# A change to a kernel

A Trainium2 kernel in raw Bass. Each change is traced through the code before it is run; then its result is given, and at the end why.

## The inputs

From the reference program:

~~~python
kernel_name = 'mk_flamingo_gated_d1_seqx_r4_0c01fd'
~~~

The reference program's inputs, by name, type and shape:

~~~text
x: float32 [16, 128, 256]
ctx_1024: float32 [16, 128, 256]
g_xattn: float32 [1]
g_ffn: float32 [1]
L0_xattn_igate_w: float32 [8, 768]
L0_xattn_igate_b: float32 [8]
L0_xattn_fgate_w: float32 [8, 768]
L0_xattn_fgate_b: float32 [8]
L0_xattn_norm_w: float32 [256]
L0_ffn_rw1: float32 [256, 1024]
L0_ffn_rb1: float32 [1024]
L0_ffn_rw2: float32 [1024, 8]
L0_ffn_rb2: float32 [8]
L0_ffn_ew1: float32 [8, 256, 1024]
L0_ffn_eb1: float32 [8, 1024]
L0_ffn_ew2: float32 [8, 1024, 256]
L0_ffn_eb2: float32 [8, 256]
~~~

## The kernel

This version passes the check below. Parts that the changes do not touch are left out, as marked.

~~~python
from contextlib import ExitStack
import numpy as np
import concourse.bass as bass
from concourse import mybir
ALU = mybir.AluOpType
ACT = mybir.ActivationFunctionType
AXX = mybir.AxisListType.X
F32 = mybir.dt.float32
F32R = mybir.dt.float32r
BF16 = mybir.dt.bfloat16
I32 = mybir.dt.int32
U32 = mybir.dt.uint32
P = 128
NB, S, C = 16, 128, 256
NH, DH = 8, 32
N = NB * S
H = 1024
NE, TOPK, CAP = 8, 2, 1024
KC = C // P
KH = H // P
PAIRS = NB // 2
TILES = (N * TOPK + NE * (P - 1)) // P
SLOTS = NE * CAP
EMPTY_ROW = SLOTS
UB = 3
assert TILES % UB == 0 and NB % 4 == 0 and PAIRS == NE
EPS_LN, EPS_DEN = 1e-5, 1e-6
SCALE = float(DH) ** -0.5
NEG = -1.0e30
class Count:
    def __init__(self, sem):
        self.sem, self.n = sem, 0
    def inc(self, ins):
        ins.then_inc(self.sem, 1)
        self.n += 1
    def wait(self, eng):
        if self.n:
            eng.wait_ge(self.sem, self.n)
    def restart(self, eng):
        self.wait(eng)
        eng.sem_clear(self.sem)
        self.n = 0
def reached(eng, sem, value):
    if isinstance(value, int) and value <= 0:
        return
    eng.wait_ge(sem, value)
def flags(j):
    return dict(att=j < PAIRS, fin=1 <= j <= PAIRS, rt=2 <= j <= PAIRS + 1, ch=3 <= j <= PAIRS + 2,
                more=j + 1 < PAIRS)
BODIES = PAIRS + 3
FULL = (4, PAIRS)
GB = 4
def build(nc, x, ctx_in, g_x, g_f, wg, gb, norm_w, rw1, rb1t, rw2, rb2, ew1, eb1t, ew2, eb2,
          cst, tri_in, tokids, meta_init, out):
    def dram(name, shape, dt):
        return nc.dram_tensor(name, shape, dt, kind="Internal").ap()
# ... lines 57 to 59 left out
    with ExitStack() as stack:
        def sb(name, shape, dt=F32):
            return stack.enter_context(nc.sbuf_tensor(name, shape, dt))
        def sem(name):
            return stack.enter_context(nc.semaphore(name))
        ps = stack.enter_context(nc.psum_tensor("ps", [P, 8, 512], F32))
# ... lines 66 to 86 left out
        w1h = sb("w1h", [P, 2, KC, H], F32R)
        w1l = sb("w1l", [P, 2, KC, H], F32R)
        w2h = sb("w2h", [P, 2, KH, C], F32R)
        w2l = sb("w2l", [P, 2, KH, C], F32R)
# ... lines 91 to 137 left out
        before = sb("before", [P, 2, NE], BF16)
# ... lines 139 to 160 left out
        sched_e = sb("sched_e", [1, TILES], I32)
# ... lines 162 to 180 left out
        LGT = ps[0:NE, 7, 0:2 * P]
        LGX = ps[:, 7, 2 * P:4 * P].rearrange("p (b t) -> p b t", b=2)
        LG = LGX[:, :, 0:NE]
        PFX = ps[:, 4, 0:2 * NE].rearrange("p (b e) -> p b e", b=2)
        CNT = ps[:, 4, 0:NE]
        T4 = ps[:, 4, :].rearrange("p (c t) -> p c t", c=4)
        GTS = ps[:, 6, 0:NB * 16].rearrange("p (b n) -> p b n", b=NB)
        FC = ps[:, 5, 0:P]
        AT = ps[:, 4, 0:P]
        MT = ps[:, 7, 0:P]
        def RH(m):
            return ps[:, 5 + m % 2, 0:2 * P]
        def row_of(p, m):
            return pairs[:, bass.ds(p, 1), m, :].rearrange("p a c -> p (a c)")
        def ctx_of(p, u):
            return row_of(p, 2 + u)
        def qk_of(p, u):
            return pairs[:, bass.ds(p, 1), 4 + 2 * u:6 + 2 * u, :].rearrange("p a m c -> p (a m c)")
        def qk_chunk(g, c):
            return (pairs[:, 2 * g:2 * g + 2, 4:8, :]
                    .rearrange("p a (u k) (d t) -> p a u k d t", u=2, d=2)[:, :, :, c // 2, c % 2, :])
        HP = ps[:, 0:2, :]
        HT = ps[:, 2:4, :].rearrange("p b (m t) -> p (b m) t", m=4)
        YP = ps[:, 4, 0:C]
        XT = ps[:, 5, 0:KC * P].rearrange("p (c t) -> p c t", c=KC)
# ... lines 206 to 212 left out
        w1h_ready = sem("w1h_ready")
        w1l_ready = sem("w1l_ready")
        w2h_ready = sem("w2h_ready")
        w2l_ready = sem("w2l_ready")
# ... lines 217 to 273 left out
        sched_ready = sem("sched_ready")
# ... lines 275 to 296 left out
        N_CST, N_LATE = 6, 7
        block = stack.enter_context(nc.Block())
        def consts(eng):
            eng.wait_ge(cst_in, 16 * N_CST)
        def late_consts(eng):
            eng.wait_ge(late_in, 16 * N_LATE)
        def tile_code(eng, i):
            return eng.value_load(sched_code[0:1, bass.ds(i, 1)], min_val=0, max_val=3 * NE - 1)
        def load_weights(eng, e, place):
            for part, src in ((0, ew1), (1, ew2)):
                rows = w_raw[:, bass.ds(place, 1), part, :].rearrange("p a n -> p (a n)")
                n = (KC, KH)[part]
                eng.dma_start(rows.rearrange("p (k n) -> p k n", k=n),
                              src[bass.ds(e, 1), :, :].rearrange("a (k p) n -> p (a k) n", p=P)).then_inc(raw_in, 16)
        def raw_weights(place, part):
            return w_raw[:, bass.ds(place, 1), part, :].rearrange("p a n -> p (a n)")
        def split_weights(w, place):
            return w[:, bass.ds(place, 1), :, :].rearrange("p a k n -> p (a k n)")
        def pool_waits(pool, step, *conditions):
            step.wait(pool)
            for sm_, v in conditions:
                reached(pool, sm_, v)
            step.inc(pool.tensor_tensor(spare[:], half[:, 0:1], half[:, 0:1], ALU.add))
            pool.wait_ge(setup_pool, 4)
            for sm_, v in conditions:
                reached(pool, sm_, v)
        @block.sync
        def _(sp):
            def load_group(g):
                for p in (2 * g, 2 * g + 1):
                    for src, m, s in ((ctx_in, 2, ctx_in_s[g]), (x, 0, x_in[g])):
                        sp.dma_start(pairs[:, p, m:m + 2, :],
                                     src[2 * p:2 * p + 2, :, :].rearrange("b p c -> p b c")).then_inc(s, 16)
# ... lines 330 to 346 left out
            def load_qk(b, p, u):
                sp.dma_start(qk[:, u, :, :].rearrange("p c t -> p (c t)"), qk_of(p, u)).then_inc(qk_in[u], 16)
            def load_m(b, u):
                sp.dma_start(m_bc[:, u, :],
                             m_dram[bass.ds(b, 1), :].rearrange("a n -> (a n)").partition_broadcast(P)
                             ).then_inc(m_bc_in[u], 16)
# ... lines 353 to 360 left out
            def body(j, f):
                if f["more"]:
                    for u in range(2):
                        sp.wait_ge(arg_ready, 2 * j + u + 1)
                        load_m(2 * j + 2 + u, u)
                        sp.wait_ge(s_done, 2 * j + u + 1)
                        load_qk(2 * j + 2 + u, j + 1, u)
                if f["fin"]:
                    p = j - 1
                    sp.wait_ge(xf_ready, p + 1)
                    sp.dma_start(out[bass.ds(p * 2 * P, 2 * P), :].rearrange("(b p) c -> p b c", p=P),
                                 xr[:]).then_inc(rows_out, 16)
                    sp.dma_start(xf_tab[bass.ds(p * 2 * P, 2 * P), :].rearrange("(b p) c -> p b c", p=P),
                                 xf[:]).then_inc(rows_out, 16)
                    if isinstance(p, int) and p in (1, PAIRS - 2):
                        if p > 1:
                            sp.wait_ge(raw_in, 32)
                        load_weights(sp, int(p > 1), int(p > 1))
            run_bodies(sp, body)
            sp.dma_start(b2.rearrange("p e c -> p (e c)"),
                         eb2.rearrange("e c -> (e c)").partition_broadcast(P)).then_inc(b2_in, 16)
            sp.wait_ge(slots_sent, 16 * 4 * PAIRS)
            sp.dma_start(meta_g[:, 0, :], meta_tab[0:P, :]).then_inc(metag_in[0], 16)
            sp.wait_ge(sched_ready, 1)
            def load_meta(i, u, dst, s):
                row = sp.value_load(sched_row[0:1, bass.ds(i, 1)], min_val=0, max_val=SLOTS)
                return row, lambda: sp.dma_start(dst[:, u, :], meta_tab[bass.ds(row, P), :]).then_inc(s, 16)
            def for_gather(i, u, j):
                _, load = load_meta(i, u, meta_g, metag_in[u])
                reached(sp, gathered[u], 16 * j)
                load()
            def for_scatter(i, u, j):
                _, load = load_meta(i, u, meta_s, metas_in[u])
                reached(sp, scattered[u], 16 * j)
                load()
            def tile_body(j, last):
                for u in range(UB):
                    if not (last and u >= UB - 2):
                        for_gather(UB * j + u + 2, (u + 2) % UB, j + (u + 2) // UB)
                    for_scatter(UB * j + u, u, j)
            for_gather(1, 1, 0)
            tile_body(0, False)
            with sp.Fori(1, TILES // UB - 1) as j:
                tile_body(j, False)
            tile_body(TILES // UB - 1, True)
            for u in range(UB):
                sp.wait_ge(scattered[u], 16 * (TILES // UB))
                sp.wait_ge(metas_in[u], 16 * (TILES // UB))
            sp.wait_ge(rows_out, 32 * PAIRS)
        @block.tensor
        def _(pe):
            def transposes_T(g, c):
                if c < 2:
                    pe.wait_ge(xn_ready, GB * (g + 1))
                else:
                    pe.wait_ge(ctx_in_s[g], 32)
                reached(pe, qkT_ready, 4 * (g - 1) + (c + 2) % 4 + 1)
                for u in range(GB):
                    src = xn[:, u, :] if c < 2 else pairs[:, 2 * g + u // 2, 2 + u % 2, :]
                    ins = pe.transpose(ps[:, c, u * P:(u + 1) * P], src[:, c % 2 * P:(c % 2 + 1) * P], ident[:])
                ins.then_inc(t_done, 1)
            def gates(g):
                reached(pe, gT_ready, g - 1)
                for n, c in enumerate((2, 3, 0, 1)):
                    pe.wait_ge(qkT_ready, 4 * g + n + 1)
                    ins = pe.matmul(ps[0:16, 4 + g % 2, :], w_gc[:, c, :], qk_chunk(g, c),
                                    start=(n == 0), stop=(n == 3))
                ins.then_inc(gates_done, 1)
            def gates_back(g):
                pe.wait_ge(gT_ready, g + 1)
                for u in range(GB):
                    ins = pe.transpose(GTS[:, GB * g + u, :], gT[:, g, u * P:(u + 1) * P], ident[0:16, 0:16])
                return ins
            def scores(b, p, u):
                pe.wait_ge(qk_in[u], 16 * (p + 1))
                reached(pe, o_ready, b)
                for g in range(2):
                    for r in range(4):
                        rows = slice(DH * r, DH * (r + 1))
                        ins = pe.matmul(S4[:, r, g * P:(g + 1) * P], qk[rows, u, 2 + g, :], qk[rows, u, g, :],
                                        start=True, stop=True, tile_position=(DH * r, 0))
                ins.then_inc(s_done, 1)
            def pv(b, u):
                pe.wait_ge(c_ready, b + 1)
                pe.wait_ge(v33_ready, b + 1)
                for h in range(NH):
                    hh = (h % 4) * 2 + h // 4
                    ins = pe.matmul(O4[:, h // 4, h % 4, :], c_sb[:, hh * P:(hh + 1) * P], v33[:, u, h, :],
                                    start=True, stop=True)
                ins.then_inc(pv_done, 1)
            def router_T(p):
                pe.wait_ge(xf_ready, p + 1)
                reached(pe, pfx_read, p - 1)
                for b in range(2):
                    for c in range(2):
                        ins = pe.transpose(T4[:, 2 * c + b, :], xf[:, b, c * P:(c + 1) * P], ident[:])
                ins.then_inc(xf_t_done, 1)
            def router_hidden(p, m):
                pe.wait_ge(xfTl_ready, p + 1)
                reached(pe, rh_ready, KH * p + m - 1)
                terms = [(w, t, k) for w, t in ((rw1h, xfTh), (rw1h, xfTl), (rw1l, xfTh)) for k in range(KC)]
                for n, (w, t, k) in enumerate(terms):
                    ins = pe.matmul(RH(m), w[:, k, m * P:(m + 1) * P], t[:, k, :],
                                    start=(n == 0), stop=(n == len(terms) - 1))
                ins.then_inc(rh_done, 1)
            def router_logits(p, half_of):
                if half_of == 0:
                    pe.wait_ge(rh_ready, KH * (p + 1))
                    reached(pe, mask_ready, p)
                for m in range(4 * half_of, 4 * half_of + 4):
                    ins = pe.matmul(LGT, rw2_sb[:, m, :], hbuf[:, m, :], start=(m == 0), stop=(m == KH - 1))
                if half_of:
                    ins.then_inc(lgT_done, 1)
            def logits_back(p):
                pe.wait_ge(lgT_ready, p + 1)
                for b in range(2):
                    ins = pe.transpose(LGX[:, b, :], lgT[:, b, :], ident[:])
                ins.then_inc(lg_done, 1)
            def prefix(p):
                pe.wait_ge(mask_ready, p + 1)
                for b in range(2):
                    pe.matmul(PFX[:, b, :], tri[:, 0, :], mask[:, b, :], start=True, stop=False)
                    ins = pe.matmul(PFX[:, b, :], tri[:, 1, :], before[:, b, :], start=False, stop=True)
                ins.then_inc(pfx_done, 1)
            def body(j, f):
                att, rt = f["att"], f["rt"]
                def hidden(*chunks):
                    if rt:
                        for m in chunks:
                            router_hidden(j - 2, m)
                if att:
                    scores(2 * j, j, 0)
                if f["ch"]:
                    router_logits(j - 3, 0)
                if rt:
                    router_T(j - 2)
                if f["ch"]:
                    router_logits(j - 3, 1)
                hidden(0)
                if f["ch"]:
                    logits_back(j - 3)
                hidden(1)
                if att:
                    pv(2 * j, 0)
                hidden(2, 3)
                if att:
                    scores(2 * j + 1, j, 1)
                hidden(4, 5)
                if att:
                    pv(2 * j + 1, 1)
                if f["ch"]:
                    prefix(j - 3)
                hidden(6, 7)
# ... lines 514 to 535 left out
            def x_transpose(i, u, j):
                pe.wait_ge(gathered[u], 16 * (j + 1))
                reached(pe, xTl_ready, i)
                for c in range(KC):
                    ins = pe.transpose(XT[:, c, :], xg[:, u, c * P:(c + 1) * P], ident[:])
                ins.then_inc(xt_done, 1)
            def layer1(i, code):
                pe.wait_ge(xTl_ready, i + 1)
                pe.wait_ge(w1l_ready, code % NE + 1)
                reached(pe, h_act, i)
                reached(pe, h_dve, i)
                terms = [(t, w, k) for t, w in ((xTh, w1h), (xTh, w1l), (xTl, w1h)) for k in range(KC)]
                for n in range(2):
                    for q, (t, w, k) in enumerate(terms):
                        ins = pe.matmul(HP[:, n, :], t[:, k, :],
                                        w[:, bass.ds(code % 2, 1), k, n * 512:(n + 1) * 512].rearrange("p a n -> p (a n)"),
                                        start=(q == 0), stop=(q == len(terms) - 1))
                ins.then_inc(l1_done, 1)
            def h_transpose(i):
                pe.wait_ge(h_act, i + 1)
                pe.wait_ge(h_dve, i + 1)
                reached(pe, hpre_ready, 2 * i)
                for m in range(KH):
                    ins = pe.transpose(HT[:, m, :], h_sb[:, m * P:(m + 1) * P], ident[:])
                ins.then_inc(ht_done, 1)
            def layer2(i, code):
                pe.wait_ge(w2l_ready, code % NE + 1)
                reached(pe, yb_ready, i)
                for m in range(KH):
                    if m % 4 == 0:
                        pe.wait_ge(hTl_ready, 2 * i + m // 4 + 1)
                    for t, w in ((hTh, w2h), (hTh, w2l), (hTl, w2h)):
                        first, last = m == 0 and (t, w) == (hTh, w2h), m == KH - 1 and t is hTl
                        ins = pe.matmul(YP, t[:, m, :],
                                        w[:, bass.ds(code % 2, 1), m, :].rearrange("p a n -> p (a n)"),
                                        start=first, stop=last)
                ins.then_inc(l2_done, 1)
            def tile_body(j, first, last):
                for u in range(UB):
                    i = UB * j + u
                    before_code = None if first and u == 0 else tile_code(pe, i - 1)
                    next_code = None if last and u == UB - 1 else tile_code(pe, i + 1)
                    if next_code is not None:
                        x_transpose(i + 1, (u + 1) % UB, j + (u + 1) // UB)
                    if before_code is not None:
                        layer2(i - 1, before_code)
                    h_transpose(i)
                    if next_code is not None:
                        layer1(i + 1, next_code)
            x_transpose(0, 0, 0)
            layer1(0, 0)
            pe.wait_ge(sched_ready, 1)
            tile_body(0, True, False)
            with pe.Fori(1, TILES // UB - 1) as j:
                tile_body(j, False, False)
            tile_body(TILES // UB - 1, False, True)
            layer2(TILES - 1, tile_code(pe, TILES - 1))
        @block.vector
        def _(ve):
            chain = Count(dve_step)
            def link(ins):
                chain.inc(ins)
                chain.wait(ve)
            def both(first, second):
                chain.inc(first)
                link(second)
            def norm_group(g):
                ve.wait_ge(x_in[g], 32)
                def x_of(u):
                    return pairs[:, 2 * g + u // 2, u % 2, :]
# ... lines 606 to 610 left out
                chain.wait(ve)
                ve.tensor_scalar(vare[:], mv[:, :, 1], EPS_LN, None, ALU.add).then_inc(var_x, 1)
                ve.wait_ge(rstd_x, g + 1)
                reached(ve, t_done, 4 * g)
                for u in range(GB):
                    ve.tensor_scalar(xn[:, u, :], x_of(u), mv[:, u, 0:1],
                                     rstd[:, u:u + 1], ALU.subtract, ALU.mult).then_inc(xn_ready, 1)
                if g:
                    copy_gates(g - 1)
            def copy_gates(g):
                ve.wait_ge(gates_done, g + 1)
                ve.tensor_copy(gT[:, g, :], ps[0:16, 4 + g % 2, :]).then_inc(gT_ready, 1)
            def gate_curves():
# ... lines 624 to 629 left out
                ve.wait_ge(lp_ready, 1)
                ve.scalar_tensor_tensor(lf[:], f_raw, 0.0, lp[:], ALU.min, ALU.subtract).then_inc(lf_ready, 1)
                ve.wait_ge(f_done, 1)
                link(ve.tensor_copy(fcum[:], FC))
                ve.tensor_tensor(a_sb[:], gts[:, :, 0:8], fcum[:].rearrange("p (b h) -> p b h", b=NB),
                                 ALU.subtract).then_inc(a_ready, 1)
                ve.wait_ge(at_done, 1)
                ve.tensor_tensor_scan(m_sb[:], zeros[:, 0:P], AT, -3.0e38, ALU.add, ALU.max).then_inc(m_ready, 1)
                ve.wait_ge(mt_done, 1)
                ve.tensor_tensor(fm[:].rearrange("p b h -> p (b h)"), fcum[:], MT, ALU.add).then_inc(fm_ready, 1)
                ve.wait_ge(nm_ready, 1)
                ve.tensor_scalar(nm[:], nm[:], EPS_DEN, None, ALU.add).then_inc(nme_ready, 1)
            def decay_arg(b, u, loads):
                ve.wait_ge(m_bc_in[u], loads)
                reached(ve, c_ready, b - 1)
                ve.tensor_tensor(d_sb[:, u, :].rearrange("p (h s) -> p h s", h=NH),
                                 a_sb[:, bass.ds(b, 1), :].rearrange("p a h -> p (a h)").unsqueeze(2)
                                 .broadcast_to([P, NH, S]),
                                 m_bc[:, u, :].rearrange("p (h s) -> p h s", h=NH),
                                 ALU.subtract).then_inc(arg_ready, 1)
            def weigh(b, u):
                ve.wait_ge(s_done, b + 1)
                ve.wait_ge(d_ready, b + 1)
                reached(ve, pv_done, b)
                ve.scalar_tensor_tensor(c_sb[:].rearrange("p (r n) -> p r n", r=4), S4, SCALE,
                                        d_sb[:, u, :].rearrange("p (r n) -> p r n", r=4),
                                        ALU.mult, ALU.mult).then_inc(c_ready, 1)
            o_pair = o_sb[:].rearrange("p b h d -> p (b h) d")
            def over_d(a):
                return a.unsqueeze(2).broadcast_to([P, 16, DH])
            def rest_of_xfT(p):
                ve.wait_ge(xfT_ready, p + 1)
                ve.tensor_tensor(xfTl.rearrange("p k t -> p (k t)"), ps[:, 4, :],
                                 xfTh.rearrange("p k t -> p (k t)").bitcast(F32), ALU.subtract).then_inc(xfTl_ready, 1)
            def rest_of_weights(part, e, place):
                wh, wl, h_ready, l_ready = ((w1h, w1l, w1h_ready, w1l_ready), (w2h, w2l, w2h_ready, w2l_ready))[part]
                ve.wait_ge(h_ready, e + 1)
                ve.tensor_tensor(split_weights(wl, place), raw_weights(place, part),
                                 split_weights(wh, place).bitcast(F32), ALU.subtract).then_inc(l_ready, 1)
            def normalise(p):
                ve.wait_ge(o_ready, 2 * (p + 1))
                rowsum = o_pair[:, :, DH]
                link(ve.scalar_tensor_tensor(nrm[:], rowsum, -1.0, rowsum, ALU.mult, ALU.max))
                link(ve.scalar_tensor_tensor(nrm[:], nrm[:], EPS_DEN,
                                             nm[:, bass.ds(2 * p, 2), :].rearrange("p b h -> p (b h)"),
                                             ALU.add, ALU.max))
                link(ve.reciprocal(den[:], nrm[:]))
                ve.tensor_tensor(hv[:], o_pair[:, :, 0:DH], over_d(den[:]), ALU.mult).then_inc(o_used, 1)
            def center(p):
                ve.wait_ge(o_used, p + 1)
                link(ve.tensor_reduce(sm[:], hv[:], AXX, ALU.add))
                link(ve.scalar_tensor_tensor(hc[:], over_d(sm[:]), -1.0 / DH, hv[:], ALU.mult, ALU.add))
                link(ve.tensor_tensor(hv[:], hc[:], hc[:], ALU.mult))
            def head_var(p):
                link(ve.tensor_reduce(vs[:], hv[:], AXX, ALU.add))
                ve.tensor_scalar(vh[:], vs[:], 1.0 / DH, EPS_LN, ALU.mult, ALU.add).then_inc(var_h, 1)
            def scale_heads(p):
                ve.wait_ge(rstd_h, p + 1)
                ve.tensor_tensor(hn[:], hc[:], over_d(rs[:]), ALU.mult).then_inc(hn_ready, 1)
            def residual(p):
                ve.wait_ge(hn_ready, p + 1)
                reached(ve, rows_out, 32 * p)
                link(ve.tensor_tensor(xr[:], hn[:].rearrange("p (b h) d -> p b (h d)", b=2),
                                      normg[:].unsqueeze(1).broadcast_to([P, 2, C]), ALU.mult))
                ve.tensor_tensor(xr[:], xr[:], pairs[:, bass.ds(p, 1), 0:2, :].rearrange("p a b c -> p (a b) c"),
                                 ALU.add).then_inc(xr_ready, 1)
            def res_var(p):
                ve.wait_ge(xr_ready, p + 1)
                both(ve.bn_stats(stats[:, 0, :], xr[:, 0, :]), ve.bn_stats(stats[:, 1, :], xr[:, 1, :]))
                both(ve.bn_aggr(mv[:, 0, :], stats[:, 0, :]), ve.bn_aggr(mv[:, 1, :], stats[:, 1, :]))
                ve.tensor_scalar(vare[:, 0:2], mv[:, 0:2, 1], EPS_LN, None, ALU.add).then_inc(var_r, 1)
            def norm_res(p):
                ve.wait_ge(rstd_r, p + 1)
                reached(ve, rows_out, 32 * p)
                reached(ve, xf_t_done, p)
                link(ve.tensor_scalar(xf[:, 0, :], xr[:, 0, :], mv[:, 0, 0:1], rstd[:, 0:1], ALU.subtract, ALU.mult))
                ve.tensor_scalar(xf[:, 1, :], xr[:, 1, :], mv[:, 1, 0:1], rstd[:, 1:2],
                                 ALU.subtract, ALU.mult).then_inc(xf_ready, 1)
            def choose(p):
                ve.wait_ge(lg_done, p + 1)
                link(ve.tensor_copy(lg[:], LG))
                both(ve.max(mx[:, 0, :], lg[:, 0, :]), ve.max(mx[:, 1, :], lg[:, 1, :]))
                both(ve.max_index(mi[:, 0, :], mx[:, 0, :], lg[:, 0, :]),
                     ve.max_index(mi[:, 1, :], mx[:, 1, :], lg[:, 1, :]))
                reached(ve, ee_ready, p)
                ve.tensor_tensor(dd[:], mx[:, :, 1:2], mx[:, :, 0:1], ALU.subtract).then_inc(diff_ready, 1)
            def mark(p):
                link(ve.tensor_copy(mif[:], mi[:, :, 0:2]))
                link(ve.tensor_tensor(oh[:], iota_e[:].unsqueeze(1).unsqueeze(1).broadcast_to([P, 2, 2, NE]),
                                      mif[:].unsqueeze(3).broadcast_to([P, 2, 2, NE]), ALU.is_equal))
                link(ve.tensor_tensor(mask[:], oh[:, :, 0, :], oh[:, :, 1, :], ALU.add))
                ve.tensor_tensor(before[:, 1, :], before[:, 0, :], mask[:, 0, :], ALU.add).then_inc(mask_ready, 1)
            def shares(p):
                ve.wait_ge(ee_ready, p + 1)
                link(ve.tensor_scalar(s1[:], ee[:], 1.0, None, ALU.add))
                link(ve.reciprocal(pr[:, :, 0:1], s1[:]))
                link(ve.tensor_tensor(pr[:, :, 1:2], ee[:], pr[:, :, 0:1], ALU.mult))
            def place(p):
                ve.wait_ge(pfx_done, p + 1)
                link(ve.tensor_tensor(pm[:], oh[:], PFX.unsqueeze(2).broadcast_to([P, 2, 2, NE]), ALU.mult))
                link(ve.tensor_reduce(pos[:], pm[:], AXX, ALU.add))
                link(ve.tensor_scalar(over[:], pos[:], float(CAP), float(4 * SLOTS), ALU.is_ge, ALU.mult))
                link(ve.scalar_tensor_tensor(slot[:], mif[:], float(CAP), pos[:], ALU.mult, ALU.add))
                reached(ve, slots_sent, 64 * p)
                link(ve.tensor_tensor(slot_i[:].rearrange("p (b k) -> p b k", b=2), slot[:], over[:], ALU.add))
                link(ve.tensor_copy(meta[:].rearrange("p (b k) a -> p b k a", b=2)[:, :, :, 0],
                                    tok_sb[:, bass.ds(2 * p, 2)].unsqueeze(2).broadcast_to([P, 2, 2])))
                link(ve.tensor_scalar(meta[:].bitcast(F32)[:, :, 1:2].rearrange("p (b k) a -> p b (k a)", b=2),
                                      pr[:], tg[:, 1:2], None, ALU.mult))
                ve.tensor_tensor(before[:, 0, :], before[:, 1, :], mask[:, 1, :], ALU.add).then_inc(slots_ready, 1)
                ve.wait_ge(slots_ready, p + 1)
                ve.tensor_copy(s1[:, 0, :], s1[:, 1, :]).then_inc(pfx_read, 1)
            def body(j, f):
                if f["rt"]:
                    rest_of_xfT(j - 2)
                if f["att"]:
                    weigh(2 * j, 0)
                if f["fin"]:
                    normalise(j - 1)
                if f["att"]:
                    decay_arg(2 * j + 1, 1, 16 * (j + 1))
                if f["fin"]:
                    center(j - 1)
                    head_var(j - 1)
                if f["ch"]:
                    choose(j - 3)
                    mark(j - 3)
                if f["att"]:
                    weigh(2 * j + 1, 1)
                if f["fin"]:
                    scale_heads(j - 1)
                    residual(j - 1)
                if f["more"]:
                    decay_arg(2 * j + 2, 0, 16 * (j + 2))
                if f["fin"]:
                    res_var(j - 1)
                if f["ch"]:
                    shares(j - 3)
                if f["fin"]:
                    norm_res(j - 1)
                if f["ch"]:
                    place(j - 3)
                if isinstance(j, int) and j == PAIRS + 1:
                    rest_of_weights(0, 0, 0)
                    rest_of_weights(1, 0, 0)
            consts(ve)
            ve.wait_ge(setup_pool, 5)
            for c in range(2):
                link(ve.tensor_copy(w_gc[:, c, :], w_gate[:, c, :]))
            ve.wait_ge(tanh_ready, 1)
            link(ve.tensor_scalar(normg[:], norm_sb[:], tg[:, 0:1], None, ALU.mult))
            ve.tensor_tensor(w_gc[:, 2:4, :], w_gate[:, 2:4, :], w_gate[:, 4:6, :], ALU.add).then_inc(setup_dve, 1)
            chain.restart(ve)
            for g in range(NB // GB):
                norm_group(g)
            chain.restart(ve)
            copy_gates(NB // GB - 1)
            gate_curves()
            late_consts(ve)
            ve.wait_ge(rw1h_ready, 1)
            ve.tensor_tensor(rw1l.rearrange("p k h -> p (k h)"), hbuf[:].rearrange("p m t -> p (m t)"),
                             rw1h.rearrange("p k h -> p (k h)").bitcast(F32), ALU.subtract).then_inc(rw1l_ready, 1)
            ve.wait_ge(nme_ready, 1)
            decay_arg(0, 0, 16)
# ... lines 794 to 800 left out
            link(ve.tensor_tensor_scan(end[:], ones_r[:], nblk[:], 0.0, ALU.mult, ALU.add))
            link(ve.tensor_tensor(start[:], end[:], nblk[:], ALU.subtract))
            link(ve.scalar_tensor_tensor(base[:], start[:], -float(P), exp_row[:], ALU.mult, ALU.add))
            def over_e(a):
                return a.unsqueeze(1).broadcast_to([1, TILES, NE])
            ti = tile_id[:].unsqueeze(2).broadcast_to([1, TILES, NE])
            link(ve.tensor_tensor(ge, ti, over_e(end[:]), ALU.is_ge))
            link(ve.tensor_tensor(gs, ti, over_e(start[:]), ALU.is_ge))
            link(ve.tensor_tensor(inr, gs, ge, ALU.subtract))
            link(ve.tensor_reduce(eidx[:], ge, AXX, ALU.add))
            link(ve.tensor_tensor(ge, ti, over_e(start[:]), ALU.is_equal))
# ... lines 812 to 818 left out
            link(ve.tensor_tensor(sched_row[:], rsum[:], emp[:], ALU.add))
            link(ve.tensor_scalar(eidx[:], eidx[:], float(NE - 1), None, ALU.min))
            link(ve.tensor_copy(sched_e[:], eidx[:]))
            ve.scalar_tensor_tensor(sched_code[:], after1[:], float(NE), eidx[:],
                                    ALU.mult, ALU.add).then_inc(sched_ready, 1)
            ve.wait_ge(sched_ready, 1)
            def copy_h(i):
                ve.wait_ge(l1_done, i + 1)
                reached(ve, ht_done, i)
                ve.tensor_copy(h_sb[:, 512:1024], HP[:, 1, :]).then_inc(h_dve, 1)
            def rest_of_x(i):
                ve.wait_ge(xT_ready, i + 1)
                ve.tensor_tensor(xTl[:].rearrange("p k t -> p (k t)"), ps[:, 5, 0:KC * P],
                                 xTh[:].rearrange("p k t -> p (k t)").bitcast(F32), ALU.subtract).then_inc(xTl_ready, 1)
            def bias_h(i, e):
                for q in range(2):
                    if q == 0:
                        ve.wait_ge(ht_done, i + 1)
                    ms = slice(4 * q, 4 * q + 4)
                    ve.tensor_tensor(hpre[:, ms, :], HT[:, ms, :],
                                     b1[:, bass.ds(e, 1), ms].rearrange("p a m -> p (a m)").unsqueeze(2)
                                     .broadcast_to([P, 4, P]), ALU.add).then_inc(hpre_ready, 1)
            def rest_of_h(i):
                for q in range(2):
                    ve.wait_ge(hT_ready, 2 * i + q + 1)
                    ms = slice(4 * q, 4 * q + 4)
                    ve.scalar_tensor_tensor(hTl[:, ms, :], hpre[:, ms, :], 0.0, hTh[:, ms, :].bitcast(F32),
                                            ALU.max, ALU.subtract).then_inc(hTl_ready, 1)
            def bias_y(i, e):
                ve.wait_ge(l2_done, i + 1)
                reached(ve, y_ready, i)
                ve.tensor_tensor(yb, YP, b2[:, bass.ds(e, 1), :].rearrange("p a c -> p (a c)"),
                                 ALU.add).then_inc(yb_ready, 1)
            def tile_body(j, first, last):
                before_code = None if first else tile_code(ve, UB * j - 1)
                for u in range(UB):
                    i = UB * j + u
                    code = tile_code(ve, i)
                    e = code % NE
                    copy_h(i)
                    if not (last and u == UB - 1):
                        rest_of_x(i + 1)
                    with ve.If(code >= NE):
                        rest_of_weights(0, e + 1, (e + 1) % 2)
                    if before_code is not None:
                        bias_y(i - 1, before_code % NE)
                    bias_h(i, e)
                    rest_of_h(i)
                    with ve.If(code >= NE):
                        rest_of_weights(1, e + 1, (e + 1) % 2)
                    before_code = code
            ve.wait_ge(b2_in, 16)
            rest_of_x(0)
            tile_body(0, True, False)
            with ve.Fori(1, TILES // UB - 1) as j:
                tile_body(j, False, False)
            tile_body(TILES // UB - 1, False, True)
            bias_y(TILES - 1, tile_code(ve, TILES - 1) % NE)
        @block.scalar
        def _(act):
            def copy_T(g, c, n):
                act.wait_ge(t_done, 4 * g + n + 1)
                act.activation(qk_chunk(g, c), ps[:, c, :].rearrange("p (a u t) -> p a u t", a=2, u=2),
                               ACT.Copy).then_inc(qkT_ready, 1)
            def decay(b, u):
                act.wait_ge(masked, b + 1)
                act.activation(d_sb[:, u, :], d_sb[:, u, :], ACT.Exp).then_inc(d_ready, 1)
            def copy_v(b, p, u):
                reached(act, pv_done, b - 1)
                act.activation(v33[:, u, :, 0:DH], ctx_of(p, u).rearrange("p (h d) -> p h d", h=NH),
                               ACT.Copy).then_inc(v33_ready, 1)
            def copy_o(b, p, u):
                act.wait_ge(pv_done, b + 1)
                reached(act, o_used, p)
                act.activation(o_sb[:, u, :, :].rearrange("p (g h) d -> p g (h d)", g=2), O2,
                               ACT.Copy).then_inc(o_ready, 1)
            def copy_xfT(p):
                act.wait_ge(xf_t_done, p + 1)
                reached(act, rh_done, KH * p)
                act.activation(xfTh.rearrange("p k t -> p (k t)"), ps[:, 4, :], ACT.Copy).then_inc(xfT_ready, 1)
            def copy_lgT(p):
                act.wait_ge(lgT_done, p + 1)
                reached(act, lg_done, p)
                act.activation(lgT[0:NE].rearrange("p b t -> p (b t)"), LGT, ACT.Identity,
                               bias=rb2_sb[:, 0:1]).then_inc(lgT_ready, 1)
            def relu(p, m):
                act.wait_ge(rh_done, KH * p + m + 1)
                reached(act, lgT_done, p)
                act.activation(hbuf[:, m, :], RH(m), ACT.Relu, bias=rb1_sb[:, m:m + 1]).then_inc(rh_ready, 1)
            def split_off(part, place):
                w, ready = ((w1h, w1h_ready), (w2h, w2h_ready))[part]
                act.activation(split_weights(w, place), raw_weights(place, part), ACT.Copy).then_inc(ready, 1)
            def gate_exp(p):
                act.wait_ge(diff_ready, p + 1)
                act.activation(ee[:], dd[:], ACT.Exp).then_inc(ee_ready, 1)
            def body(j, f):
                att, rt = f["att"], f["rt"]
                def relus(*chunks):
                    if rt:
                        for m in chunks:
                            relu(j - 2, m)
                if att:
                    decay(2 * j, 0)
                    copy_v(2 * j, j, 0)
                if rt:
                    copy_xfT(j - 2)
                if f["ch"]:
                    copy_lgT(j - 3)
                relus(0, 1)
                if att:
                    decay(2 * j + 1, 1)
                    copy_v(2 * j + 1, j, 1)
                    copy_o(2 * j, j, 0)
                relus(2, 3)
                if f["ch"]:
                    gate_exp(j - 3)
                relus(4, 5)
                if att:
                    copy_o(2 * j + 1, j, 1)
                relus(6, 7)
                if isinstance(j, int) and j == PAIRS:
                    act.wait_ge(raw_in, 32)
                    split_off(0, 0)
                    split_off(1, 0)
# ... lines 943 to 960 left out
            def copy_x(i):
                act.wait_ge(xt_done, i + 1)
                reached(act, l1_done, i)
                act.activation(xTh[:].rearrange("p k t -> p (k t)"), ps[:, 5, 0:KC * P], ACT.Copy).then_inc(xT_ready, 1)
            def copy_h(i):
                act.wait_ge(l1_done, i + 1)
                reached(act, ht_done, i)
                act.activation(h_sb[:, 0:512], HP[:, 0, :], ACT.Copy).then_inc(h_act, 1)
            def relu_h(i):
                for q in range(2):
                    act.wait_ge(hpre_ready, 2 * i + q + 1)
                    if q == 0:
                        reached(act, l2_done, i)
                    ms = slice(4 * q, 4 * q + 4)
                    act.activation(hTh[:, ms, :], hpre[:, ms, :], ACT.Relu).then_inc(hT_ready, 1)
            def gate_y(i, u, j):
                act.wait_ge(yb_ready, i + 1)
                act.wait_ge(metas_in[u], 16 * (j + 1))
                act.activation(y[:, u, :], yb, ACT.Copy,
                               scale=meta_s[:, u, 1:2].bitcast(F32)).then_inc(y_ready, 1)
            def tile_body(j, first, last):
                for u in range(UB):
                    i = UB * j + u
                    code = tile_code(act, i)
                    e = code % NE
                    copy_h(i)
                    if not (last and u == UB - 1):
                        copy_x(i + 1)
                    with act.If(code >= NE):
                        act.wait_ge(raw_in, 32 * (e + 2))
                        split_off(0, (e + 1) % 2)
                    with act.If(code >= 2 * NE):
                        low_e = act.value_load(sched_e[0:1, bass.ds(i, 1)], min_val=0, max_val=NE - 3)
                        act.wait_ge(w1l_ready, e + 1)
                        act.wait_ge(w2l_ready, e + 1)
                        load_weights(act, low_e + 2, low_e % 2)
                    if not (first and u == 0):
                        gate_y(i - 1, (u - 1) % UB, j if u else j - 1)
                    relu_h(i)
                    with act.If(code >= NE):
                        split_off(1, (e + 1) % 2)
            copy_x(0)
            act.wait_ge(sched_ready, 1)
            tile_body(0, True, False)
            with act.Fori(1, TILES // UB - 1) as j:
                tile_body(j, False, False)
            tile_body(TILES // UB - 1, False, True)
            gate_y(TILES - 1, UB - 1, TILES // UB - 1)
        @block.gpsimd
        def _(pool):
            pool.memset(v33[:], 1.0).then_inc(setup_pool, 1)
            pool.memset(zeros[:], 0.0).then_inc(setup_pool, 1)
            pool.memset(lgT[:], 0.0).then_inc(setup_pool, 1)
            pool.memset(before[:], 0.0).then_inc(setup_pool, 1)
            step = Count(pool_step)
            def power(dst, src, n, var_sem, rstd_sem, value):
                pool.wait_ge(var_sem, value)
                pool.tensor_tensor(dst[:, 0:n], src[:, 0:n], half[:, 0:n], ALU.pow).then_inc(rstd_sem, 1)
            def causal(b, u):
                pool_waits(pool, step, (arg_ready, b + 1))
                pool.affine_select(out=d_sb[:, u, :].rearrange("p (h s) -> p h s", h=NH),
                                   in_=d_sb[:, u, :].rearrange("p (h s) -> p h s", h=NH),
                                   pattern=[[0, NH], [1, S]], compare_op=ALU.is_ge, fill=NEG,
                                   base=0, channel_multiplier=-1).then_inc(masked, 1)
            def send_slots(p):
                pool_waits(pool, step, (slots_ready, p + 1))
                for q in range(4):
                    pool.indirect_dma_start(
                        meta_tab, bass.IndirectOffsetOnAxis(slot_i[:].bitcast(U32)[:, q:q + 1], 0),
                        meta[:, q, :], None, bounds_check=SLOTS - 1, oob_is_err=False).then_inc(slots_sent, 16)
            def body(j, f):
                if f["att"]:
                    causal(2 * j + 1, 1)
                if f["fin"]:
                    power(rs, vh, 16, var_h, rstd_h, j)
                if f["more"]:
                    causal(2 * j + 2, 0)
                if f["fin"]:
                    power(rstd, vare, 2, var_r, rstd_r, j)
                if f["ch"]:
                    send_slots(j - 3)
            pool.memset(half[:], -0.5).then_inc(setup_pool, 1)
            pool.wait_ge(setup_pool, 5)
            for g in range(NB // GB):
                power(rstd, vare, GB, var_x, rstd_x, g + 1)
            pool.wait_ge(setup_dve, 1)
            pool.wait_ge(tables_init, 48)
            causal(0, 0)
            run_bodies(pool, body, step)
            pool.wait_ge(slots_sent, 16 * 4 * (NB // 2))
            pool.wait_ge(rows_out, 32 * PAIRS)
            def gather(i, u, j):
                pool_waits(pool, step, (metag_in[u], 16 * (j + 1)), (xt_done, i - 2))
                pool.indirect_dma_start(xg[:, u, :], None, xf_tab,
                                        bass.IndirectOffsetOnAxis(meta_g[:, u, 0:1].bitcast(U32), 0),
                                        bounds_check=N + P - 1, oob_is_err=True).then_inc(gathered[u], 16)
            def scatter(i, u, j):
                v, jj = (u - 1) % UB, (j if u else j - 1)
                pool_waits(pool, step, (y_ready, i + 1), (scattered[v], 16 * (jj + 1)))
                pool.indirect_dma_start(out, bass.IndirectOffsetOnAxis(meta_s[:, u, 0:1].bitcast(U32), 0),
                                        y[:, u, :], None, bounds_check=N + P - 1, oob_is_err=True,
                                        compute_op=ALU.add).then_inc(scattered[u], 16)
            def tile_body(j, first, last):
                for u in range(UB):
                    i = UB * j + u
                    if not (last and u >= UB - 2):
                        gather(i + 2, (u + 2) % UB, j + (u + 2) // UB)
                    if not (first and u == 0):
                        scatter(i - 1, (u - 1) % UB, j if u else j - 1)
                step.restart(pool)
            gather(0, 0, 0)
            gather(1, 1, 0)
            step.restart(pool)
            tile_body(0, True, False)
            with pool.Fori(1, TILES // UB - 1) as j:
                tile_body(j, False, False)
            tile_body(TILES // UB - 1, False, True)
            scatter(TILES - 1, UB - 1, TILES // UB - 1)
def run_bodies(eng, body, steps=None):
    lo, hi = FULL
    def run(j, f):
        body(j, f)
        if steps:
            steps.restart(eng)
    if steps:
        steps.restart(eng)
    for j in range(lo):
        run(j, flags(j))
    full = flags(lo)
    with eng.Fori(lo, hi - 1) as j:
        run(j, full)
    for j in range(hi - 1, BODIES):
        run(j, flags(j))
_INS = ["x", "ctx_1024", "g_xattn", "g_ffn", "wg", "gb", "L0_xattn_norm_w", "L0_ffn_rw1", "rb1t",
        "L0_ffn_rw2", "L0_ffn_rb2", "L0_ffn_ew1", "eb1t", "L0_ffn_ew2", "L0_ffn_eb2",
        "cst", "tri", "tokids", "meta_init"]
def kernel(**inputs):
# ... lines 1098 to 1106 left out
    a["gb"] = _np.concatenate([a["L0_xattn_igate_b"][order], a["L0_xattn_fgate_b"][order]])
    a["rb1t"] = a["L0_ffn_rb1"].reshape(KH, P).T
    a["eb1t"] = a["L0_ffn_eb1"].reshape(NE, KH, P).transpose(2, 0, 1)
    cst = _np.zeros((P, 320), _np.float32)
    cst[:, 0:P] = _np.eye(P)
# ... lines 1112 to 1120 left out
    a["tri"] = tri.astype(ml_dtypes.bfloat16)
    a["tokids"] = (_np.arange(NB)[None, :] * P + _np.arange(P)[:, None]).astype(_np.int32)
    meta_init = _np.zeros((SLOTS + P, 2), _np.int32)
    meta_init[:, 0] = N + _np.arange(SLOTS + P) % P
# ... lines 1125 to 1127 left out
    for name in _INS:
        v = _np.ascontiguousarray(a[name])
        arrays[f"in_{name}_dram"] = v
        args.append(nc.dram_tensor(f"in_{name}_dram", v.shape, _mybir.dt.from_np(v.dtype), kind="ExternalInput").ap())
    out = nc.dram_tensor("out_0_dram", (N + P, C), _mybir.dt.float32, kind="ExternalOutput").ap()
# ... lines 1133 to 1136 left out
~~~

## The check

Each version is built for the chip and then run in the instruction-level simulator with its race detector on. The run must end, and the outputs must be finite and agree with the reference within bounds. A version can fail by a data race, a semaphore race, a deadlock, NaN or inf, wrong values, a read of memory that it has not written, or a refusal by the build. The simulator fills memory that was never written with NaN and refuses most reads of bytes that still belong to an earlier tile.

## Change 1, to the kernel above

~~~diff
--- before.py
+++ after.py
@@ -559,7 +559,7 @@
                     ins = pe.transpose(HT[:, m, :], h_sb[:, m * P:(m + 1) * P], ident[:])
                 ins.then_inc(ht_done, 1)
             def layer2(i, code):
-                pe.wait_ge(w2l_ready, code % NE + 1)
+                pe.wait_ge(w2l_ready, 2 * (code % NE) + 2)
                 reached(pe, yb_ready, i)
                 for m in range(KH):
                     if m % 4 == 0:
@@ -661,11 +661,10 @@
                 ve.wait_ge(xfT_ready, p + 1)
                 ve.tensor_tensor(xfTl.rearrange("p k t -> p (k t)"), ps[:, 4, :],
                                  xfTh.rearrange("p k t -> p (k t)").bitcast(F32), ALU.subtract).then_inc(xfTl_ready, 1)
-            def rest_of_weights(part, e, place):
-                wh, wl, h_ready, l_ready = ((w1h, w1l, w1h_ready, w1l_ready), (w2h, w2l, w2h_ready, w2l_ready))[part]
-                ve.wait_ge(h_ready, e + 1)
-                ve.tensor_tensor(split_weights(wl, place), raw_weights(place, part),
-                                 split_weights(wh, place).bitcast(F32), ALU.subtract).then_inc(l_ready, 1)
+            def rest_of_w1(e, place):
+                ve.wait_ge(w1h_ready, e + 1)
+                ve.tensor_tensor(split_weights(w1l, place), raw_weights(place, 0),
+                                 split_weights(w1h, place).bitcast(F32), ALU.subtract).then_inc(w1l_ready, 1)
             def normalise(p):
                 ve.wait_ge(o_ready, 2 * (p + 1))
                 rowsum = o_pair[:, :, DH]
@@ -719,12 +718,11 @@
                                       mif[:].unsqueeze(3).broadcast_to([P, 2, 2, NE]), ALU.is_equal))
                 link(ve.tensor_tensor(mask[:], oh[:, :, 0, :], oh[:, :, 1, :], ALU.add))
                 ve.tensor_tensor(before[:, 1, :], before[:, 0, :], mask[:, 0, :], ALU.add).then_inc(mask_ready, 1)
-            def shares(p):
+            def place(p):
                 ve.wait_ge(ee_ready, p + 1)
                 link(ve.tensor_scalar(s1[:], ee[:], 1.0, None, ALU.add))
                 link(ve.reciprocal(pr[:, :, 0:1], s1[:]))
                 link(ve.tensor_tensor(pr[:, :, 1:2], ee[:], pr[:, :, 0:1], ALU.mult))
-            def place(p):
                 ve.wait_ge(pfx_done, p + 1)
                 link(ve.tensor_tensor(pm[:], oh[:], PFX.unsqueeze(2).broadcast_to([P, 2, 2, NE]), ALU.mult))
                 link(ve.tensor_reduce(pos[:], pm[:], AXX, ALU.add))
@@ -740,12 +738,12 @@
                 ve.wait_ge(slots_ready, p + 1)
                 ve.tensor_copy(s1[:, 0, :], s1[:, 1, :]).then_inc(pfx_read, 1)
             def body(j, f):
-                if f["rt"]:
-                    rest_of_xfT(j - 2)
                 if f["att"]:
                     weigh(2 * j, 0)
                 if f["fin"]:
                     normalise(j - 1)
+                if f["rt"]:
+                    rest_of_xfT(j - 2)
                 if f["att"]:
                     decay_arg(2 * j + 1, 1, 16 * (j + 1))
                 if f["fin"]:
@@ -764,14 +762,11 @@
                 if f["fin"]:
                     res_var(j - 1)
                 if f["ch"]:
-                    shares(j - 3)
+                    place(j - 3)
                 if f["fin"]:
                     norm_res(j - 1)
-                if f["ch"]:
-                    place(j - 3)
                 if isinstance(j, int) and j == PAIRS + 1:
-                    rest_of_weights(0, 0, 0)
-                    rest_of_weights(1, 0, 0)
+                    rest_of_w1(0, 0)
             consts(ve)
             ve.wait_ge(setup_pool, 5)
             for c in range(2):
@@ -858,14 +853,12 @@
                     copy_h(i)
                     if not (last and u == UB - 1):
                         rest_of_x(i + 1)
-                    with ve.If(code >= NE):
-                        rest_of_weights(0, e + 1, (e + 1) % 2)
                     if before_code is not None:
                         bias_y(i - 1, before_code % NE)
                     bias_h(i, e)
                     rest_of_h(i)
                     with ve.If(code >= NE):
-                        rest_of_weights(1, e + 1, (e + 1) % 2)
+                        rest_of_w1(e + 1, (e + 1) % 2)
                     before_code = code
             ve.wait_ge(b2_in, 16)
             rest_of_x(0)
@@ -989,16 +982,16 @@
                     with act.If(code >= NE):
                         act.wait_ge(raw_in, 32 * (e + 2))
                         split_off(0, (e + 1) % 2)
-                    with act.If(code >= 2 * NE):
-                        low_e = act.value_load(sched_e[0:1, bass.ds(i, 1)], min_val=0, max_val=NE - 3)
-                        act.wait_ge(w1l_ready, e + 1)
-                        act.wait_ge(w2l_ready, e + 1)
-                        load_weights(act, low_e + 2, low_e % 2)
                     if not (first and u == 0):
                         gate_y(i - 1, (u - 1) % UB, j if u else j - 1)
                     relu_h(i)
                     with act.If(code >= NE):
                         split_off(1, (e + 1) % 2)
+                    with act.If(code >= 2 * NE):
+                        low_e = act.value_load(sched_e[0:1, bass.ds(i, 1)], min_val=0, max_val=NE - 3)
+                        act.wait_ge(w1l_ready, e + 1)
+                        act.wait_ge(w2l_ready, 2 * e + 2)
+                        load_weights(act, low_e + 2, low_e % 2)
             copy_x(0)
             act.wait_ge(sched_ready, 1)
             tile_body(0, True, False)
@@ -1022,6 +1015,12 @@
                                    in_=d_sb[:, u, :].rearrange("p (h s) -> p h s", h=NH),
                                    pattern=[[0, NH], [1, S]], compare_op=ALU.is_ge, fill=NEG,
                                    base=0, channel_multiplier=-1).then_inc(masked, 1)
+            def rest_of_w2(e, place, q):
+                pool.wait_ge(w2h_ready, e + 1)
+                n = KH * C // 2
+                cols = slice(q * n, (q + 1) * n)
+                pool.tensor_tensor(split_weights(w2l, place)[:, cols], raw_weights(place, 1)[:, cols],
+                                   split_weights(w2h, place)[:, cols].bitcast(F32), ALU.subtract).then_inc(w2l_ready, 1)
             def send_slots(p):
                 pool_waits(pool, step, (slots_ready, p + 1))
                 for q in range(4):
@@ -1039,6 +1038,9 @@
                     power(rstd, vare, 2, var_r, rstd_r, j)
                 if f["ch"]:
                     send_slots(j - 3)
+                if isinstance(j, int) and j == PAIRS + 1:
+                    rest_of_w2(0, 0, 0)
+                    rest_of_w2(0, 0, 1)
             pool.memset(half[:], -0.5).then_inc(setup_pool, 1)
             pool.wait_ge(setup_pool, 5)
             for g in range(NB // GB):
@@ -1061,16 +1063,25 @@
                                         y[:, u, :], None, bounds_check=N + P - 1, oob_is_err=True,
                                         compute_op=ALU.add).then_inc(scattered[u], 16)
             def tile_body(j, first, last):
+                before_code = None if first else tile_code(pool, UB * j - 1)
                 for u in range(UB):
                     i = UB * j + u
+                    code = tile_code(pool, i)
                     if not (last and u >= UB - 2):
                         gather(i + 2, (u + 2) % UB, j + (u + 2) // UB)
+                    if before_code is not None:
+                        with pool.If(before_code >= NE):
+                            rest_of_w2(before_code % NE + 1, (before_code + 1) % 2, 1)
                     if not (first and u == 0):
                         scatter(i - 1, (u - 1) % UB, j if u else j - 1)
+                    with pool.If(code >= NE):
+                        rest_of_w2(code % NE + 1, (code + 1) % 2, 0)
+                    before_code = code
                 step.restart(pool)
             gather(0, 0, 0)
             gather(1, 1, 0)
             step.restart(pool)
+            pool.wait_ge(sched_ready, 1)
             tile_body(0, True, False)
             with pool.Fori(1, TILES // UB - 1) as j:
                 tile_body(j, False, False)
~~~

### Trace

1. The diff, in order.
 - PE `layer2`: threshold on `w2l_ready` becomes `2 * (code % NE) + 2`.
 - DVE: `rest_of_weights` becomes `rest_of_w1`; it touches only `w1l`, `w1h`, `w_raw` part 0, `w1h_ready` and `w1l_ready`.
 - DVE: `shares` is merged into `place`.
 - DVE body: `rest_of_xfT` moves below `weigh` and `normalise`; `place` moves above `norm_res`; the j = 9 tail does only w1.
 - DVE tiles: `rest_of_w1` moves after `rest_of_h`; the w2 part goes.
 - ACT tiles: `load_weights` moves to the end, with `w2l_ready` at `2 * e + 2`.
 - Pool: new `rest_of_w2` in halves, at j = 9 and in tiles, plus `tile_code` reads and `sched_ready`.

2. Operands of `rest_of_w2`. `KH * C // 2` is 1024, so `cols` is 0:1024 or 1024:2048. `split_weights(w2l, place)` is [128, 8·256] = [128, 2048], and `raw_weights(place, 1)` is sliced the same way. All are SBUF and 4-byte, and no operand is in PSUM, which the Trainium skill's GPSIMD reference forbids to that engine. Both halves together cover the row. That page also warns that consecutive Pool instructions do not order the eight cores. Each core here reads only its own partitions, and the inputs come from ACT and DMA, so the warning does not bite.

3. Who writes what Pool now reads? `tile_code(pool, ...)` reads `sched_code`, written by DVE with `sched_ready`. `pool.wait_ge(sched_ready, 1)` stands before the first `tile_body`, so the read is covered. The place is `(code + 1) % 2`; code is `after1 * 8 + e`, and 8 is even, so parity equals that of e. The lines forming `after1` (812 to 818) are left out. The existing consumers show that `code >= NE` asks for expert e+1 to be split and `code >= 2 * NE` for e+2 to be loaded.

4. Counts on `w2l_ready`. At j = 9 two increments for expert 0 make 2. Suppose tile 0 is expert 0 with the flag: Pool tile 0 does half 0 of expert 1 (3), tile 1 does half 1 (4). If tile 1 is also flagged, its own half 0 of expert 2 follows half 1 of expert 1, giving 5, then 6 at tile 2. The order per expert holds because half 1 precedes the new half 0 in the body. PE for expert e waits 2e+2: 2, 4, 6. Across the `Fori` edge `before_code` is reloaded with `tile_code(pool, UB * j - 1)`, so half 1 for a flag at u = 2 is not lost. At tile 38 a half 1 would be missed, but no later tile would consume it.

5. Could Pool overwrite `w2l` while PE reads it? Let tile i be the flagged tile of expert e. Pool writes place (e+1)%2, last used by expert e−1 up to tile i−1. `pool.wait_ge(w2h_ready, e + 1)` with e+1 passed in means count e+2, raised by ACT `split_off(1, ...)` after `relu_h(i)`, whose q = 0 waits `l2_done` ≥ i. So layer2(i−1) is complete, and the chain of waits protects both halves.

6. Could `w2h` or `w_raw` be rewritten under Pool? `w2h[(e+1)%2]` is next rewritten for e+3, after `l2_done` covers expert e+1, and that layer2 waited for both Pool halves. Raw place e%2 is rewritten by `load_weights(act, low_e + 2, low_e % 2)` after `w1l_ready` ≥ e+1 and `w2l_ready` ≥ 2e+2, exactly both subtractions of expert e. ACT's own reads finished earlier, since those counts follow `w1h_ready` and `w2h_ready`.

7. `w1l` is written later. Rewriting place (e+1)%2 follows DVE `copy_h(i)`, which waits `l1_done` ≥ i+1, so expert e−1 is finished with layer1. Does the delay starve PE? Worst case: expert e has one tile, so `layer1(i+1)` waits `w1l_ready` e+2. DVE must first pass `bias_h(i)` (`ht_done`, from `h_transpose(i)`, before that layer1), `rest_of_h(i)` (ACT `relu_h(i)`, needing `l2_done` i, also earlier on PE) and `bias_y(i-1)` (layer2(i−1), earlier). No cycle arises there.

8. Can Pool and ACT block each other? ACT at the end of tile i waits 2e+2. Expert e's half 1 sits at latest in Pool tile i, after `gather(i + 2)` and before `scatter(i - 1)`. That gather needs `xt_done` ≥ i, a transpose PE issued in tile i−2, plus metadata from SP. SP's `for_scatter` ahead of it needs scatters at least three tiles back. Half 1 needs `w2h_ready` from an earlier ACT tile. Nothing needs ACT to leave tile i.
 Pool `scatter(i - 1)` needs `gate_y(i - 1)`, which ACT issues before the moved load. Half 0 in tile i needs `split_off(1)` of ACT tile i, which also precedes it.
 PE layer2(i+1), in PE tile i+2, follows x_transpose(i+3); `gather(i + 3)` is ahead of half 1 in Pool tile i+1. The queue orders are consistent.

9. Pool at j = 9. `send_slots(6)` waits `slots_ready` ≥ 7, from DVE `place(6)`, so the Pool write to `w2l[:, 0]` starts after almost the same DVE prefix as the old tail. `w2h_ready` ≥ 1 comes from ACT at j = 8, which waits `raw_in` 32. Allocations on lines 91 to 137 are left out, so possible views over these buffers cannot be examined.

10. `rest_of_xfT` moved down. It gates PE `hidden(0)`. Does anything now ahead of it wait for `hidden(0)`? `weigh(2 * j, 0)` needs `scores`, first on PE, `decay`, first on ACT, and `pv_done` ≥ 2j from the previous body. `normalise(j - 1)` needs `o_ready` 2j, also from the previous body. Neither depends on it.
 Bank 4: `rest_of_xfT` still precedes `mark`, whose `mask_ready` admits `prefix`, so PFX cannot overwrite T4 early. `c_ready` no longer implies the bank 4 read, but before `pv(2 * j, 0)` PE has passed `xfTl_ready` in `hidden(0)`. That wait keeps the order.

11. `place` before `norm_res`. `pfx_done` p+1 needs PE to pass `pv(2j+1, 1)`, `hidden(4, 5)` and `logits_back`. Their DVE producers (`weigh(2j+1, 1)`, `mark`, `rest_of_xfT`) all stand earlier in the body. PE needs `xf_ready` j only in the next body. `slots_sent` 64p comes from the previous Pool body. Pool's `power` for `rstd_r` needs only `res_var`, still ahead of `place`, and `norm_res` then uses `mv` and `rstd`, which `place` leaves alone. `pr` and `s1` remain linked. No wait was lost with `shares`: `ee_ready` and the links moved with it.

12. Weighing. No fault followed from the printed lines. The riskiest access is the DMA into `w_raw` while Pool may still be subtracting; `act.wait_ge(w2l_ready, 2 * e + 2)` closes it. What remains uncertain is unseen overlap of buffers and Pool register addressing inside `If`. The forecast is that the version will pass.

Verdict before the run: it passes the check (chance of passing: 84 in 100).

### Result

The version passed the check.

## Why change 1 passed

A near version deadlocked:

~~~text
DeadlockException: Deadlock detected!
simulate(): machine quiescent with 6 timeline(s) still parked — deadlock:
  Core 0: PL waits for an instruction of its own.
  The program has branches, so an instruction said to be still to come may never run.
  Core 0: PL is stuck at I-6701 (EventSemaphore, just before kernel.py:319): pool_step (Sem156) is 5 and must be >= 6. PL I-6702 (TensorTensor, kernel.py:319) would add 1, but comes 1 instruction after this wait, on the same engine; 26 more instructions would add to it.
[cut]
~~~

From that version to this one:

~~~diff
--- before.py
+++ after.py
@@ -719,10 +719,9 @@
                 link(ve.tensor_tensor(mask[:], oh[:, :, 0, :], oh[:, :, 1, :], ALU.add))
                 ve.tensor_tensor(before[:, 1, :], before[:, 0, :], mask[:, 0, :], ALU.add).then_inc(mask_ready, 1)
-            def shares(p):
+            def place(p):
                 ve.wait_ge(ee_ready, p + 1)
                 link(ve.tensor_scalar(s1[:], ee[:], 1.0, None, ALU.add))
                 link(ve.reciprocal(pr[:, :, 0:1], s1[:]))
                 link(ve.tensor_tensor(pr[:, :, 1:2], ee[:], pr[:, :, 0:1], ALU.mult))
-            def place(p):
                 ve.wait_ge(pfx_done, p + 1)
                 link(ve.tensor_tensor(pm[:], oh[:], PFX.unsqueeze(2).broadcast_to([P, 2, 2, NE]), ALU.mult))
@@ -740,10 +739,10 @@
                 ve.tensor_copy(s1[:, 0, :], s1[:, 1, :]).then_inc(pfx_read, 1)
             def body(j, f):
-                if f["rt"]:
-                    rest_of_xfT(j - 2)
                 if f["att"]:
                     weigh(2 * j, 0)
                 if f["fin"]:
                     normalise(j - 1)
+                if f["rt"]:
+                    rest_of_xfT(j - 2)
                 if f["att"]:
                     decay_arg(2 * j + 1, 1, 16 * (j + 1))
@@ -764,9 +763,7 @@
                     res_var(j - 1)
                 if f["ch"]:
-                    shares(j - 3)
+                    place(j - 3)
                 if f["fin"]:
                     norm_res(j - 1)
-                if f["ch"]:
-                    place(j - 3)
                 if isinstance(j, int) and j == PAIRS + 1:
                     rest_of_w1(0, 0)
@@ -1020,5 +1017,5 @@
                                    base=0, channel_multiplier=-1).then_inc(masked, 1)
             def rest_of_w2(e, place, q):
-                pool_waits(pool, step, (w2h_ready, e + 1))
+                pool.wait_ge(w2h_ready, e + 1)
                 n = KH * C // 2
                 cols = slice(q * n, (q + 1) * n)
~~~

The easiest place to break is `rest_of_w2`, which sits under `pool.If(...)` in the Pool tile loop. `Count.inc` raises `self.n` when the program is built, whether or not the branch runs, while `pool_step` rises only when the instruction executes. Any counted step inside a conditional therefore leaves later `step.wait` thresholds one too high on every tile that skips it. This rule comes from the code of `Count`.

The passing version opens the helper with `pool.wait_ge(w2h_ready, e + 1)` and increments only `w2l_ready`, so in the tile loop gathers and scatters alone feed `step`, and they run unconditionally. `step.restart(pool)` then waits for exactly what executed.

The near version had `pool_waits(pool, step, (w2h_ready, e + 1))` there. Its message fits: Pool is parked before a `TensorTensor` that would itself add 1, with `pool_step` at 5 and at least 6 required. The message does not name the branch, but its numbers do. In the first `tile_body` six counted steps precede `gather(4)`, and the sixth is half 0 of tile 1 under `pool.If(code >= NE)`, so skipping it leaves 5 where 6 are required. The 26 further increments are the 3 left in that body after the parked one, 12 in the loop body, 10 in the last body and 1 in the final scatter. The other differing lines are on DVE and do not touch `pool_step`.

`w2l_ready` escapes the problem because its thresholds are computed from `code`: `2 * (code % NE) + 2` and `2 * e + 2`, not from a build-time count.

On a chip. No chip run of this version is shown, and a pass in the simulator leaves that open.

The trace in hindsight. The forecast was right. Steps 4, 6 and 8 decided it: two increments per expert against 2e+2, the reload after both subtractions, and acyclic queue order. The trace never asked whether `pool_step` stays balanced across an untaken `If`, the risk the near run exposed; it quoted the plain `w2h_ready` wait in step 5 without saying why it is not counted. Steps 3 and 9 rested on left-out lines: the forming of `after1` and the allocations. The pass settles, for the simulated inputs, step 12's doubts about buffer overlap and Pool addressing inside `If`; other expert loads are not run.

To carry over. When work moves under a run-time `If`, check that no build-time counter such as `Count` is advanced inside it, because a skipped branch leaves every later threshold of that counter too high.
